# A change to a kernel

A Trainium2 kernel in raw Bass. Each change is traced through the code before it is run; then its result is given, and at the end why.

## The inputs

The reference program's inputs, by name, type and shape:

~~~text
x: float32 [12500, 128]
src: int32 [200000]
dst: int32 [200000]
edge_attr_4: float32 [200000, 4]
edge_weight: float32 [200000]
node_vec1: float32 [12500, 1]
L0_gnn_sc_ws: float32 [32, 32]
L0_gnn_sc_wv: float32 [32, 32]
L0_gnn_lin1_ws: float32 [32, 32]
L0_gnn_lin1_wv: float32 [32, 32]
L0_gnn_fc_w1: float32 [8, 64]
L0_gnn_fc_w2: float32 [64, 64]
L0_gnn_fc_w3: float32 [64, 128]
L0_gnn_lin2_ws: float32 [64, 32]
L0_gnn_lin2_wv: float32 [64, 32]
L0_gnn_alpha_w: float32 [64, 1]
~~~

## The kernel

This version passes the check below. Parts that the changes do not touch are left out, as marked.

~~~python
from contextlib import ExitStack
import numpy as np
import concourse.bass as bass
from concourse import mybir
F32 = mybir.dt.float32
I32 = mybir.dt.int32
ALU = mybir.AluOpType
ACT = mybir.ActivationFunctionType
AX_X = mybir.AxisListType.X
P = 128
NODES, DIM = 12500, 128
EDGES = 200000
MUL, RBF, HID = 32, 8, 64
CUTOFF = 6.0
EPS = 1e-5
TILES = 6
GROUP = TILES * P
SLOTS = 4
QUAD = SLOTS * GROUP
ITERS = EDGES // QUAD
assert EDGES - ITERS * QUAD <= GROUP
HALF = QUAD // 2
SEGS = 16
SEG = QUAD // SEGS
# ... lines 25 to 30 left out
PAIRS = TILES // 2
META = 5 * TILES
NO_NODE = 1 << 20
NBLK = -(-NODES // P)
NB = 4
STEPS = NBLK // NB
# ... lines 37 to 45 stand in the diff
TURN = float(np.nextafter(np.float32(2 * np.pi), np.float32(0)))
def at_least(eng, sem, value):
    if not isinstance(value, int) or value > 0:
        eng.wait_ge(sem, value)
# ... lines 50 to 56 stand in the diff
    def node_rows(table, step):
        return table[bass.ds(step * (NB * P), NB * P), :].rearrange("(b p) d -> p b d", p=P)
    def rest_rows(table, j):
        lo = (STEPS * NB + j) * P
# ... lines 61 to 68 left out
    def blocks(n):
        return NB if n < STEPS else REST
# ... lines 71 to 76 left out
    with ExitStack() as top:
        def sb(name, shape, dt=F32, ctx=top):
            return ctx.enter_context(nc.sbuf_tensor(name, shape, dt))
        agg = sb("agg", [P, (NBLK + 1) * COLS])
        skip = sb("skip", [P, NBLK * DIM])
        ident = sb("ident", [P, P])
        iota1 = sb("iota1", [P, P])
        sel_freq = sb("sel_freq", [SEGS, P])
        sel_one = sb("sel_one", [SEGS, P])
# ... lines 86 to 93 stand in the diff
        row1 = sb("row1", [P, GB, GROUP])
        win_lo = sb("win_lo", [P, GB])
        win_hi = sb("win_hi", [P, GB])
        at_lo = sb("at_lo", [P, GROUPS])
# ... lines 98 to 102 left out
        with ExitStack() as st:
            def s1(name, shape, dt=F32):
                return sb(name, shape, dt, st)
            def sem(name):
                return st.enter_context(nc.semaphore(name))
            XB, HB, OB = 6, 3, 3
# ... lines 109 to 111 left out
            mean_var = s1("mean_var", [P, XB, NB, 2])
            std = s1("std", [P, XB, NB])
            rstd = s1("rstd", [P, XB, NB])
            h = s1("h", [P, 2, NB, DIM])
            hT = s1("hT", [P, HB, NB * P])
# ... lines 117 to 125 stand in the diff
            freq = s1("freq", [SEGS, P])
# ... lines 127 to 150 left out
            psT = st.enter_context(nc.psum_tensor("psT", [P, 2, NB * P], F32))
# ... lines 152 to 154 left out
            x_in = [sem(f"x_in{b}") for b in range(XB)]
            lin_stored = [sem(f"lin_stored{b}") for b in range(OB)]
# ... lines 157 to 163 stand in the diff
            agg_zero, windows_set = sem("agg_zero"), sem("windows_set")
            bn_done, mean_ready, std_ready, rstd_ready, scale_set = (
                sem("bn_done"), sem("mean_ready"), sem("std_ready"), sem("rstd_ready"), sem("scale_set"))
            h_ready, transposed, hT_ready, lin_done, evacuated = (
                sem("h_ready"), sem("transposed"), sem("hT_ready"), sem("lin_done"), sem("evacuated"))
            attr_turned, attr_ready, w_sc_ready, const_step = (
                sem("attr_turned"), sem("attr_ready"), sem("w_sc_ready"), sem("const_step"))
            dst_real, row_and, row_ready, win_step, place_step = (
                sem("dst_real"), sem("row_and"), sem("row_ready"), sem("win_step"), sem("place_step"))
            diag_ready, spread, span_row = sem("diag_ready"), sem("spread"), sem("span_row")
            abs_ready, a_ready, turns_ready, rounded, frac_set, cos_ready, half_ready, cut_ready = (
# ... lines 175 to 183 stand in the diff
                    def load_x(n):
                        if n < STEPS:
                            sp.dma_start(xq[:, n % XB], node_rows(x, n)).then_inc(x_in[n % XB], 16)
                        else:
                            for r in range(REST):
# ... lines 189 to 203 stand in the diff
                    sp.dma_start(attr_raw[0:NBLK - 1, :], node_vec[0:(NBLK - 1) * P, :].rearrange("(b p) o -> b (p o)", p=P)).then_inc(attr_in, 16)
                    sp.dma_start(attr_raw[NBLK - 1:NBLK, 0:NODES - (NBLK - 1) * P],
                                 node_vec[(NBLK - 1) * P:, :].rearrange("(b p) o -> b (p o)", b=1)).then_inc(attr_in, 16)
# ... lines 207 to 218 left out
                    for u in range(SLOTS):
                        sp.dma_start(src_ix[:, u, :], src[edges(0, u)].rearrange("(p j) -> p j", j=TILES)).then_inc(first_src, 16)
# ... lines 221 to 228 stand in the diff
                        if n == 4:
# ... lines 230 to 237 left out
                    for b in range(OB):
                        sp.wait_ge(lin_stored[b], 16 * (len(range(b, STEPS, OB)) + (REST if b == STEPS % OB else 0)))
                    sp.wait_ge(cut_out, 16)
                @block.gpsimd
                def _(pool):
# ... lines 243 to 263 stand in the diff
                    pool.iota(part_i[:], pattern=[[0, 1]], base=0, channel_multiplier=1).then_inc(iotas, 1)
                    pool.iota(freq_i[:], pattern=[[0, SEGS], [1, RBF]], base=1, channel_multiplier=0).then_inc(iotas, 1)
                    pool.affine_select(out=sel_one[:], in_=sel_one[:], compare_op=ALU.is_ge, fill=0.0, base=0,
                                       pattern=[[1, P]], channel_multiplier=-RBF).then_inc(shaped, 1)
# ... lines 268 to 288 left out
                def _(act):
# ... lines 290 to 294 left out
                    def copy_hT(n):
                        if n <= STEPS:
                            act.wait_ge(transposed, n + 1)
# ... lines 298 to 304 stand in the diff
                        at_least(act, lin_stored[n % OB], 16 * (n // OB))
                        for k in range(blocks(n)):
# ... lines 307 to 328 stand in the diff
                            copy_hT(0)
                    for n in range(STEPS + 1):
# ... lines 331 to 337 left out
                        if n in (3, 5, 7):
                            b, rows = (n - 3) // 2, group_blocks()[(n - 3) // 2][1]
                            act.wait_ge(dst_in[b], 16)
                            act.activation(dst_f[0:rows, b, :], dst_i[0:rows, b, :], ACT.Copy).then_inc(dst_real, 1)
# ... lines 342 to 348 stand in the diff
                        if n <= STEPS:
                            pe.wait_ge(h_ready, n + 1)
                            at_least(pe, hT_ready, n - 1)
                            for k in range(blocks(n)):
                                last = pe.transpose(psT[:, n % 2, k * P:(k + 1) * P], h[:, n % 2, k, :], ident[:])
                            last.then_inc(transposed, 1)
                    def product(n):
                        pe.wait_ge(hT_ready, n + 1)
                        at_least(pe, evacuated, n - 1)
                        for k in range(blocks(n)):
# ... lines 359 to 365 stand in the diff
                        last.then_inc(spread, 1)
# ... lines 367 to 380 left out
                def _(dve):
# ... lines 382 to 424 left out
                    def places():
                        dve.wait_ge(spread, 1)
                        dve.tensor_copy(base_i[:], psW[:, 0:GROUPS]).then_inc(place_step, 1)
                        dve.wait_ge(place_step, 3)
                        dve.tensor_scalar(off_i[:], base_i[:], P - 1, None, ALU.bitwise_and).then_inc(place_step, 1)
                        dve.tensor_scalar(blk0_i[:], base_i[0:1, :], 7, None, ALU.logical_shift_right).then_inc(place_step, 1)
                        dve.wait_ge(place_step, 4)
                        dve.tensor_copy(at_hi[:], off_i[:]).then_inc(place_step, 1)
                        dve.wait_ge(place_step, 6)
                        dve.tensor_scalar(at_lo[:], at_hi[:], part_f[:, 0:1], None, ALU.is_le).then_inc(place_step, 1)
                        dve.tensor_scalar(at_hi[:], at_hi[:], part_f[:, 0:1], None, ALU.is_gt).then_inc(place_step, 1)
                        dve.tensor_scalar(blk_f[:], blk0_i[:], -1.0, None, ALU.add).then_inc(place_step, 1)
                        dve.wait_ge(span_row, 1)
                        dve.tensor_reduce(span_max[:], psA[0:1, 0:P], AX_X, ALU.max).then_inc(place_step, 1)
                        dve.wait_ge(place_step, 10)
                        dve.tensor_copy(span_i[:], span_max[:]).then_inc(place_step, 1)
                        dve.wait_ge(place_step, 11)
# ... lines 442 to 452 stand in the diff
                    means(0)
                    dve.tensor_scalar(harmonic_i[:], part_i[:], RBF - 1, None, ALU.bitwise_and).then_inc(const_step, 1)
# ... lines 455 to 462 left out
                    for n in range(2, STEPS + 1):
# ... lines 464 to 480 left out
                        if n in (10, 12, 14):
# ... lines 482 to 503 stand in the diff
                    dve.wait_ge(half_ready, 1)
# ... lines 505 to 508 left out
        with ExitStack() as st:
            def s2(name, shape, dt=F32):
                return sb(name, shape, dt, st)
            sems = []
            def sem(name):
                sems.append(st.enter_context(nc.semaphore(name)))
                return sems[-1]
            key_all = s2("key_all", [P, 2, GROUP])
            meta = s2("meta", [P, SLOTS, META])
# ... lines 518 to 525 stand in the diff
            one = s2("one", [P, 1])
            k_turn = s2("k_turn", [P, SEG])
            frac = s2("frac", [P, SEG])
            sine = s2("sine", [P, SEG])
# ... lines 530 to 536 stand in the diff
            w_s = s2("w_s", [P, TILES, MUL])
            msg = s2("msg", [P, 2, TILES, MSG])
            ps_rbf = st.enter_context(nc.psum_tensor("ps_rbf", [P, 2, 256], F32))
            ps_h1 = st.enter_context(nc.psum_tensor("ps_h1", [P, 2, 512], F32))
            ps_h2 = st.enter_context(nc.psum_tensor("ps_h2", [P, 512], F32))
            ps_w = st.enter_context(nc.psum_tensor("ps_w", [P, 8 * P], F32))
            ps_sums = st.enter_context(nc.psum_tensor("ps_sums", [P, 512], F32))
# ... lines 544 to 557 left out
            onehot_ready, lin_sh_ready, dot_ready = sem("onehot_ready"), sem("lin_sh_ready"), sem("dot_ready")
# ... lines 559 to 563 left out
            hT_landed, x_landed, sc_scaled, skip_ready = sem("hT_landed"), sem("x_landed"), sem("sc_scaled"), sem("skip_ready")
# ... lines 565 to 568 left out
            def ps_key(u):
                return ps_slot(u)[:, 4 * TILES:]
            def sh_vec(u):
                harm = ps_slot(u)[:, 0:4 * TILES].rearrange("p (t m) -> p t m", m=4)
                return harm[:, :, 1:4].unsqueeze(3).to_broadcast([P, TILES, 3, MUL])
            def lin_s(u):
# ... lines 575 to 582 stand in the diff
                return m[:, :, 0:MUL], m[:, :, MUL:2 * MUL], vec[:, :, :, 0, :], vec[:, :, :, 1, :]
            def spread_m(ap):
                return ap.unsqueeze(2).to_broadcast([P, TILES, 3, MUL])
            with nc.Fori(0, passes):
                with nc.Block() as block:
                    @block.sync
                    def _(sp):
# ... lines 590 to 595 left out
                        def load_aq(i):
                            for k, table in enumerate((a_table, cut_table)):
                                for half in range(2):
                                    lo = half * (SEGS // 2)
# ... lines 600 to 614 stand in the diff
                            sp.wait_ge(key_step, 3 + 2 * (b + 1))
# ... lines 616 to 623 left out
                        def body(i, share):
# ... lines 625 to 642 stand in the diff
                            sp.wait_ge(src_in[u], 16 * ITERS)
                            load_src(0, u)
                        sp.wait_ge(aq_in, 64 * (ITERS + 2))
                        for u in range(SLOTS):
# ... lines 647 to 654 stand in the diff
                            if not first:
# ... lines 656 to 672 left out
                    def _(pe):
# ... lines 674 to 692 left out
                        def layer3(i, u):
                            i, u = i + u // SLOTS, u % SLOTS
                            pe.wait_ge(h2_ready, i * UNITS + u + 1)
                            at_least(pe, w_read, i * SLOTS + u)
                            at_least(pe, agg_ready, i * SLOTS + u - 1)
                            cols = h2[:, u, :].rearrange("p (c j) -> p j c", j=PAIRS)
# ... lines 699 to 714 stand in the diff
                            n = i * SLOTS + u
                            pe.wait_ge(count_ready, n + 1)
                            pe.wait_ge(sumT_ready, n + 1)
# ... lines 718 to 727 stand in the diff
                        layer2(0, 0)
# ... lines 729 to 731 left out
                        def body(i, share=False, last=False):
                            for u in range(SLOTS):
                                if u == 0:
                                    spread_aq(i + 1)
                                if u > 0:
                                    node_layer(i, u - 1)
                                elif not isinstance(i, int) or i > 0:
# ... lines 739 to 754 stand in the diff
                        segment_sum(ITERS, 0)
                        node_layer(ITERS, 0)
                    @block.scalar
                    def _(act):
# ... lines 759 to 773 left out
                        def scale_lin(i, u):
# ... lines 775 to 779 left out
                            for j in range(TILES):
                                last = act.activation(lin_sh0[:, u % 2, j, :], lin_g[:, u, j, :], ACT.Copy, scale=meta[:, u, 4 * j:4 * j + 1])
                            last.then_inc(lin_sh0_ready, 1)
                        def copy_sums(i, u):
                            n = i * SLOTS + u
# ... lines 785 to 794 stand in the diff
                        silu1(0, 1)
# ... lines 796 to 800 left out
                        def body(i, share=False, last=False):
# ... lines 802 to 808 stand in the diff
                                    silu1(i, u + 3)
                                if not last or u + 2 <= SLOTS:
# ... lines 811 to 819 stand in the diff
                    @block.vector
                    def _(dve):
# ... lines 822 to 854 left out
                        def products(i, u):
# ... lines 856 to 858 left out
                            dve.wait_ge(gathered[u], 16 * TILES * (i + 1))
                            dve.wait_ge(meta_ready, i * SLOTS + u + 1)
                            dve.tensor_tensor(lin_sh[:], lin_v(u), sh_vec(u), ALU.mult).then_inc(lin_sh_ready, 1)
# ... lines 862 to 869 stand in the diff
                            n = i * SLOTS + u
                            o00, o11, o01, o10 = message(u)
                            scaled = lin_sh0[:, u % 2]
# ... lines 873 to 884 left out
                            dve.tensor_tensor(o01, spread_m(w_s[:]), sh_vec(u), ALU.mult).then_inc(msg_ready, 1)
# ... lines 886 to 902 stand in the diff
                            g = i * SLOTS + OFFSET[u] // GROUP
                            blk = dve.value_load(blk_i[0:1, bass.ds(g, 1)], min_val=0, max_val=NBLK - 1)
                            dve.wait_ge(l2_ready, n + 1)
# ... lines 906 to 920 left out
                        def body(i, share=False, last=False):
                            for u in range(SLOTS):
                                n = i * SLOTS + u
                                if u > 0:
                                    earlier = (i, u - 1)
                                else:
                                    earlier = None if isinstance(i, int) and i == 0 else (i - 1, SLOTS - 1)
                                late(i + (u + 1) // SLOTS, (u + 1) % SLOTS, earlier)
                                counts(i + (u + 1) // SLOTS, (u + 1) % SLOTS)
                                if u == 0:
                                    fractions(i + 1)
                                if not last or u < SLOTS - 1:
                                    products(i + (u + 2) // SLOTS, (u + 2) % SLOTS)
# ... lines 934 to 947 stand in the diff
                        accumulate(ITERS, 0)
                assert [s.num for s in sems] == list(range(sems[0].num, sems[0].num + len(sems)))
                nc.sync.sem_clear(range(sems[0].num, sems[0].num + len(sems)))
                nc.all_engine_barrier()
        with ExitStack() as st:
            def s3(name, shape, dt=F32):
# ... lines 954 to 972 stand in the diff
                    for n in range(STEPS):
                        sp.wait_ge(low_ready, n + 1)
                        sp.wait_ge(high_ready, n + 1)
# ... lines 976 to 981 left out
                def _(dve):
# ... lines 983 to 990 left out
                    dve.tensor_tensor(gain[:], alpha[:], scale[:], ALU.mult).then_inc(gain_ready, 1)
                    dve.wait_ge(gain_ready, 1)
# ... lines 993 to 1000 stand in the diff
                    act.wait_ge(pre_ready, 1)
# ... lines 1002 to 1016 stand in the diff
# ... lines 1017 to 1036 left out
~~~

## The check

Each version is built for the chip and then run in the instruction-level simulator with its race detector on. The run must end, and the outputs must be finite and agree with the reference within bounds. A version can fail by a data race, a semaphore race, a deadlock, NaN or inf, wrong values, a read of memory that it has not written, or a refusal by the build. The simulator fills memory that was never written with NaN and refuses most reads of bytes that still belong to an earlier tile.

## Change 1, to the kernel above

~~~diff
--- before.py
+++ after.py
@@ -37,9 +37,8 @@
 REST = NBLK - STEPS * NB
 REST_ROWS = [min(P, NODES - (STEPS * NB + j) * P) for j in range(REST)]
 MSG = 8 * MUL
-PAIRED = NBLK // 2
-assert NBLK == 2 * PAIRED and REST == 2
-ALPHA, COUNT, COLS = DIM, DIM + 1, DIM + 2
+assert REST == 2 and NB == 4
+ALPHA, COUNT, COLS = 0, DIM + 1, DIM + 2
 TINY = 2e-5
 FAR = 65536.0
 ROUND = 1.5 * 2 ** 23
@@ -50,7 +49,7 @@
 def gnn_kernel(nc, x, src, dst, sh, dist, node_vec, sc_ws, sc_wv, lin1_ws, lin1_wv,
                fc_w1, fc_w2, fc_w3, lin2_ws, lin2_wv, alpha_w, out):
     lin_table = nc.dram_tensor("lin_table", [NODES, DIM], F32, kind="Internal").ap()
-    hT_table = nc.dram_tensor("hT_table", [PAIRED, P, 2 * P], F32, kind="Internal").ap()
+    hT_table = nc.dram_tensor("hT_table", [STEPS + 1, P, NB * P], F32, kind="Internal").ap()
     a_table = nc.dram_tensor("a_table", [EDGES_PAD], F32, kind="Internal").ap()
     cut_table = nc.dram_tensor("cut_table", [EDGES_PAD], F32, kind="Internal").ap()
     key_table = nc.dram_tensor("key_table", [GROUPS * GROUP], F32, kind="Internal").ap()
@@ -86,8 +85,8 @@
         w1 = sb("w1", [P, SEGS // 2, P])
         w2 = sb("w2", [P, P])
         w3 = sb("w3", [P, 2, P])
-        w_lin2 = sb("w_lin2", [P, 2, DIM + 1])
         w_sc = sb("w_sc", [P, DIM])
+        w_lin2 = sb("w_lin2", [P, 2, 1 + HID])
         row_scale = sb("row_scale", [P, NBLK])
         attr_lin2 = sb("attr_lin2", [P, NBLK])
         dst_f = sb("dst_f", [P, GB, GROUP])
@@ -117,9 +116,7 @@
             lin_out = s1("lin_out", [P, OB, NB, DIM])
             w_lin1 = s1("w_lin1", [P, DIM])
             w_sc_m = s1("w_sc_m", [P, DIM])
-            wv_in = s1("wv_in", [P, MUL])
             eps = s1("eps", [P, 1])
-            zero = s1("zero", [P, 1])
             ones = s1("ones", [P, P])
             iota_i = s1("iota_i", [P, P], I32)
             freq_i = s1("freq_i", [SEGS, P], I32)
@@ -157,7 +154,7 @@
             hT_stored = [sem(f"hT_stored{b}") for b in range(HB)]
             dst_in = [sem(f"dst_in{b}") for b in range(GB)]
             dist_in, attr_in, first_src = sem("dist_in"), sem("attr_in"), sem("first_src")
-            w_lin1_in, w_sc_in, wv_landed, w_edges_in = sem("w_lin1_in"), sem("w_sc_in"), sem("wv_landed"), sem("w_edges_in")
+            w_lin1_in, w_edges_in = sem("w_lin1_in"), sem("w_edges_in")
             a_out, cut_out = sem("a_out"), sem("cut_out")
             attr_zeroed, weights_zeroed, filled, shaped, iotas = (
                 sem("attr_zeroed"), sem("weights_zeroed"), sem("filled"), sem("shaped"), sem("iotas"))
@@ -175,9 +172,8 @@
                 sem("abs_ready"), sem("a_ready"), sem("turns_ready"), sem("rounded"), sem("frac_set"), sem("cos_ready"),
                 sem("half_ready"), sem("cut_ready"))
             AGG = (NBLK + 1) * COLS
-            CLEAR_POOL = AGG * 2 // 5
-            CLEAR_ACT = AGG - AGG // 4
-            PIECES = 6
+            CLEAR_POOL = AGG * 3 // 4
+            PIECES = 16
             with nc.Block() as block:
                 @block.sync
                 def _(sp):
@@ -189,15 +185,33 @@
                                 sp.dma_start(xq[0:REST_ROWS[r], n % XB, r], rest_rows(x, r)).then_inc(x_in[n % XB], 16)
                     def store(n):
                         sp.wait_ge(hT_ready, n + 1)
-                        pairs = blocks(n) // 2
-                        sp.dma_start(hT_table[2 * n:2 * n + pairs].rearrange("h p c -> p h c"),
-                                     hT[:, n % HB, 0:blocks(n) * P].rearrange("p (h c) -> p h c", h=pairs)).then_inc(hT_stored[n % HB], 16)
+                        cols = slice(0, blocks(n) * P)
+                        sp.dma_start(hT_table[n, :, cols], hT[:, n % HB, cols]).then_inc(hT_stored[n % HB], 16)
                         sp.wait_ge(evacuated, n + 1)
                         if n < STEPS:
                             sp.dma_start(node_rows(lin_table, n), lin_out[:, n % OB]).then_inc(lin_stored[n % OB], 16)
                         else:
                             for r in range(REST):
                                 sp.dma_start(rest_rows(lin_table, r), lin_out[0:REST_ROWS[r], n % OB, r]).then_inc(lin_stored[n % OB], 16)
+                    def load_weights(n):
+                        if n < 2 * RBF:
+                            half, q = n // (SEGS // 2), n % (SEGS // 2)
+                            sp.dma_start(w1[n * RBF:(n + 1) * RBF, q, half * HID:(half + 1) * HID], fc_w1).then_inc(w_edges_in, 16)
+                        if n < 2:
+                            rows = slice(n * HID, (n + 1) * HID)
+                            sp.dma_start(w2[rows, rows], fc_w2).then_inc(w_edges_in, 16)
+                            sp.dma_start(w3[rows, n, :], fc_w3).then_inc(w_edges_in, 16)
+                        if n == 2:
+                            sp.dma_start(w_sc_m[0:MUL, 0:MUL], sc_ws).then_inc(w_edges_in, 16)
+                            sp.dma_start(w_lin2[0:HID, 0, 1:1 + MUL], lin2_ws).then_inc(w_edges_in, 16)
+                            sp.dma_start(w_lin2[0:HID, 0, 0:1], alpha_w).then_inc(w_edges_in, 16)
+                        if 3 <= n < 6:
+                            m = n - 3
+                            lo = (m + 1) * MUL
+                            sp.dma_start(w_sc_m[MUL + m:DIM:3, lo:lo + MUL], sc_wv).then_inc(w_edges_in, 16)
+                            rows = slice(HID, P) if m != 1 else slice(0, HID)
+                            lo = (1 + MUL, 0, MUL)[m]
+                            sp.dma_start(w_lin2[rows, (m + 1) // 2, lo:lo + MUL], lin2_wv).then_inc(w_edges_in, 16)
                     load_x(0)
                     load_x(1)
                     sp.wait_ge(attr_zeroed, 1)
@@ -221,8 +235,10 @@
                     for n in range(2):
                         sp.wait_ge(h_ready, n + 1)
                         load_x(n + XB)
+                    sp.wait_ge(weights_zeroed, 6)
                     for n in range(STEPS + 1):
                         store(n)
+                        load_weights(n)
                         if n + 2 + XB <= STEPS:
                             sp.wait_ge(h_ready, n + 3)
                             load_x(n + 2 + XB)
@@ -243,21 +259,19 @@
                     def normalize(n):
                         pool.wait_ge(mean_ready, n + 1)
                         at_least(pool, transposed, n - 1)
-                        for k in range(blocks(n)):
-                            last = pool.tensor_scalar(h[:, n % 2, k, :], xq[:, n % XB, k, :], mean_var[:, n % XB, k, 0:1], 0.0,
-                                                      ALU.subtract, ALU.max)
-                        last.then_inc(h_ready, 1)
+                        k = blocks(n)
+                        mean = mean_var[:, n % XB, 0:k, 0].unsqueeze(2).to_broadcast([P, k, DIM])
+                        pool.tensor_tensor(h[:, n % 2, 0:k, :], xq[:, n % XB, 0:k, :], mean, ALU.subtract).then_inc(h_ready, 1)
                     def rows(b):
                         n = group_blocks()[b][1]
                         pool.wait_ge(row_and, b + 1)
                         pool.tensor_scalar(row1[0:n, b, :], dst_i[0:n, b, :], 1.0, None, ALU.add).then_inc(row_ready, 1)
                     pool.memset(attr_raw[:], 0.0).then_inc(attr_zeroed, 1)
-                    pool.memset(zero[:], 0.0).then_inc(filled, 1)
                     pool.memset(eps[:], EPS).then_inc(filled, 1)
                     pool.memset(ident[:], 0.0).then_inc(filled, 1)
                     pool.memset(sel_one[:], 1.0).then_inc(filled, 1)
                     pool.memset(ones[:], 1.0).then_inc(filled, 1)
-                    pool.wait_ge(filled, 4)
+                    pool.wait_ge(filled, 2)
                     pool.affine_select(out=ident[:], in_=ident[:], compare_op=ALU.not_equal, fill=1.0, base=0,
                                        pattern=[[-1, P]], channel_multiplier=1).then_inc(shaped, 1)
                     pool.iota(iota_i[:], pattern=[[1, P]], base=1, channel_multiplier=0).then_inc(iotas, 1)
@@ -298,7 +312,7 @@
                             if n >= HB:
                                 act.wait_ge(lin_done, n - HB + 1)
                                 act.wait_ge(hT_stored[n % HB], 16 * (n // HB))
-                            act.activation(hT[:, n % HB, 0:blocks(n) * P], psT[:, n % 2, 0:blocks(n) * P], ACT.Copy).then_inc(hT_ready, 1)
+                            act.activation(hT[:, n % HB, 0:blocks(n) * P], psT[:, n % 2, 0:blocks(n) * P], ACT.Relu).then_inc(hT_ready, 1)
                     def evacuate(n):
                         act.wait_ge(lin_done, n + 1)
                         act.wait_ge(scale_set, n + 1)
@@ -307,22 +321,7 @@
                             blk = n * NB + k
                             last = act.activation(lin_out[:, n % OB, k, :], psN[:, n % 2, k, :], ACT.Copy, scale=row_scale[:, blk:blk + 1])
                         last.then_inc(evacuated, 1)
-                    act.wait_ge(weights_zeroed, 6)
-                    act.dma_start(w_sc_m[0:MUL, 0:MUL], sc_ws).then_inc(w_sc_in, 16)
-                    for m in range(3):
-                        lo = (m + 1) * MUL
-                        act.dma_start(w_sc_m[MUL + m:DIM:3, lo:lo + MUL], sc_wv).then_inc(w_sc_in, 16)
-                    for half in range(2):
-                        rows = slice(half * HID, (half + 1) * HID)
-                        act.dma_start(wv_in[rows, :], lin2_wv).then_inc(wv_landed, 16)
-                        act.dma_start(w2[rows, rows], fc_w2).then_inc(w_edges_in, 16)
-                        act.dma_start(w3[rows, half, :], fc_w3).then_inc(w_edges_in, 16)
-                    act.dma_start(w_lin2[0:HID, 0, 0:MUL], lin2_ws).then_inc(w_edges_in, 16)
-                    act.dma_start(w_lin2[0:HID, 0, DIM:], alpha_w).then_inc(w_edges_in, 16)
-                    for s in range(SEGS):
-                        half, q = s // (SEGS // 2), s % (SEGS // 2)
-                        act.dma_start(w1[s * RBF:(s + 1) * RBF, q, half * HID:(half + 1) * HID], fc_w1).then_inc(w_edges_in, 16)
-                    act.wait_ge(filled, 2)
+                    act.wait_ge(filled, 1)
                     for n in range(AHEAD):
                         sqrt(n)
                         if n == 1:
@@ -342,7 +341,6 @@
                         if n == STEPS - AHEAD:
                             act.wait_ge(frac_set, 1)
                             act.activation(turns[:], turns[:], ACT.Sin, scale=-TURN).then_inc(cos_ready, 1)
-                    act.activation(agg[:, CLEAR_POOL:CLEAR_ACT], zero[:].to_broadcast([P, CLEAR_ACT - CLEAR_POOL]), ACT.Copy).then_inc(agg_zero, 1)
                 @block.tensor
                 def _(pe):
                     def turn(n):
@@ -359,7 +357,7 @@
                             last = pe.matmul(psN[:, n % 2, k, :], hT[:, n % HB, k * P:(k + 1) * P], w_lin1[:], start=True, stop=True)
                         last.then_inc(lin_done, 1)
                     def spread_windows():
-                        pe.wait_ge(filled, 5)
+                        pe.wait_ge(filled, 4)
                         pe.wait_ge(diag_ready, GB)
                         for b, n in group_blocks():
                             last = pe.matmul(psW[:, b * P:b * P + n], ones[0:n, :], base_diag[0:n, b, 0:n], start=True, stop=True)
@@ -442,11 +440,9 @@
                         dve.tensor_scalar(more_i[:], span_i[:], 7, None, ALU.logical_shift_right).then_inc(place_step, 1)
                         dve.wait_ge(place_step, 12)
                         dve.tensor_scalar(passes_i[:], more_i[:], 1.0, None, ALU.add).then_inc(place_step, 1)
-                    def by_m(t):
-                        return t.rearrange("p (c m) -> p m c", m=3)
                     for w in (w_lin1, w_sc_m, w1, w2, w_lin2, w3):
                         dve.memset(w[:], 0.0).then_inc(weights_zeroed, 1)
-                    dve.memset(agg[:, CLEAR_ACT:], 0.0).then_inc(agg_zero, 1)
+                    dve.memset(agg[:, CLEAR_POOL:], 0.0).then_inc(agg_zero, 1)
                     stats(0)
                     dve.wait_ge(iotas, 3)
                     dve.tensor_copy(part_f[:], part_i[:]).then_inc(const_step, 1)
@@ -482,22 +478,18 @@
                             windows((n - 10) // 2)
                         if n == 15:
                             widest_span()
+                        if n == 20:
+                            places()
                         if n == 17:
                             dve.wait_ge(rounded, 1)
                             dve.scalar_tensor_tensor(out=turns[:], in0=d_abs[:], scalar=ROUND, in1=turns[:],
                                                      op0=ALU.subtract, op1=ALU.subtract).then_inc(frac_set, 1)
                     factor(STEPS)
                     scale(STEPS)
-                    places()
-                    dve.wait_ge(w_sc_in, 16 * 4)
+                    dve.wait_ge(w_edges_in, 16 * (SEGS + 13))
                     dve.tensor_copy(w_sc[:, 0:MUL], w_sc_m[:, 0:MUL]).then_inc(w_sc_ready, 1)
-                    dve.tensor_copy(by_m(w_sc[:, MUL:]), w_sc_m[:, MUL:].rearrange("p (m c) -> p m c", m=3)).then_inc(w_sc_ready, 1)
-                    dve.wait_ge(wv_landed, 16 * 2)
-                    dve.wait_ge(weights_zeroed, 5)
-                    for c, half, m in ((0, 1, 0), (1, 0, 1), (1, 1, 2)):
-                        rows = slice(half * HID, (half + 1) * HID)
-                        dve.tensor_copy(by_m(w_lin2[rows, c, MUL:DIM])[:, m, :], wv_in[rows, :]).then_inc(w_sc_ready, 1)
-                    dve.wait_ge(w_edges_in, 16 * (SEGS + 6))
+                    dve.tensor_copy(w_sc[:, MUL:].rearrange("p (c m) -> p m c", m=3),
+                                    w_sc_m[:, MUL:].rearrange("p (m c) -> p m c", m=3)).then_inc(w_sc_ready, 1)
                     dve.wait_ge(const_step, 7)
                     dve.tensor_scalar(w1[:], w1[:], per_harmonic[:, 0:1], float(CUTOFF / np.pi), ALU.mult, ALU.mult).then_inc(const_step, 1)
                     dve.tensor_scalar(w3[:], w3[:], float(HID ** -0.5), None, ALU.mult).then_inc(const_step, 1)
@@ -518,8 +510,8 @@
             lin_g = s2("lin_g", [P, SLOTS, TILES, DIM])
             aq = s2("aq", [SEGS, 2, SEG])
             quot = s2("quot", [SEGS, SEG])
-            hT_in = s2("hT_in", [P, 2 * P])
-            x_in = s2("x_in", [P, 2, DIM])
+            hT_in = s2("hT_in", [P, NB * P])
+            x_in = s2("x_in", [P, NB, DIM])
             scaled = s2("scaled", [P, 2, DIM])
             edge_count = s2("edge_count", [P, 2, P])
             sumT = s2("sumT", [P, 2, MSG])
@@ -530,7 +522,7 @@
             rbf = s2("rbf", [P, SEG])
             h1 = s2("h1", [P, 2, UNIT])
             h2 = s2("h2", [P, SLOTS, UNIT])
-            onehot = s2("onehot", [P, 2, TILES, P])
+            onehot = s2("onehot", [P, 2, P, TILES])
             lin_sh = s2("lin_sh", [P, TILES, 3, MUL])
             dot = s2("dot", [P, TILES, MUL])
             lin_sh0 = s2("lin_sh0", [P, 2, TILES, DIM])
@@ -575,8 +567,9 @@
                 return lin_g[:, u, :, 0:MUL]
             def lin_v(u):
                 return lin_g[:, u, :, MUL:].rearrange("p t (m c) -> p t m c", m=3)
-            SHARE = PAIRED - 1
             REST_X = 16 * REST
+            def skips(i):
+                return 2 * i + 1
             def message(u):
                 m = msg[:, u % 2]
                 vec = m[:, :, 2 * MUL:MSG].rearrange("p t (m o c) -> p t m o c", m=3, o=2)
@@ -600,15 +593,15 @@
                                     sp.dma_start(aq[lo:lo + SEGS // 2, k, :],
                                                  table[bass.ds(i * HALF + half * (EDGES_PAD // 2), HALF)].rearrange(
                                                      "(s c) -> s c", c=SEG)).then_inc(aq_in, 16)
-                        def load_rest_pair():
-                            sp.dma_start(hT_in[:], hT_table[SHARE]).then_inc(hT_landed, 16)
+                        def load_rest():
+                            sp.dma_start(hT_in[:, 0:REST * P], hT_table[STEPS, :, 0:REST * P]).then_inc(hT_landed, 16)
                             for r in range(REST):
                                 sp.dma_start(x_in[0:REST_ROWS[r], r], rest_rows(x, r)).then_inc(x_landed, 16)
-                        def load_pair(p):
-                            sp.dma_start(hT_in[:], hT_table[bass.ds(p, 1)].rearrange("o p c -> p (o c)")).then_inc(hT_landed, 16)
-                            sp.dma_start(x_in[:], x[bass.ds(p * (2 * P), 2 * P), :].rearrange("(b p) d -> p b d", p=P)).then_inc(x_landed, 16)
+                        def load_step(n):
+                            sp.dma_start(hT_in[:], hT_table[bass.ds(n, 1)].rearrange("o p c -> p (o c)")).then_inc(hT_landed, 16)
+                            sp.dma_start(x_in[:], node_rows(x, n)).then_inc(x_landed, 16)
                         load_aq(0)
-                        load_rest_pair()
+                        load_rest()
                         for u in range(SLOTS):
                             load_harm(0, u)
                         for b, n in group_blocks():
@@ -625,18 +618,19 @@
                             for u in range(SLOTS):
                                 sp.wait_ge(gathered[u], 16 * TILES * (i + 1))
                                 load_src(i + 1, u)
-                                if u == 1:
+                                if u == 0:
                                     sp.wait_ge(rbf_spread, i + 2)
                                     load_aq(i + 2)
                                 sp.wait_ge(msg_ready, i * SLOTS + u + 1)
                                 load_key(i + 1, u)
                                 load_harm(i + 1, u)
                                 if u == 3 and share:
-                                    sp.wait_ge(skip_ready, i + 1)
-                                    load_pair(i)
-                        with sp.Fori(0, SHARE) as i:
+                                    sp.wait_ge(skip_ready, skips(i))
+                                    load_step(i)
+                        body(0, share=True)
+                        with sp.Fori(1, STEPS) as i:
                             body(i, share=True)
-                        with sp.Fori(SHARE, ITERS) as i:
+                        with sp.Fori(STEPS, ITERS) as i:
                             body(i, share=False)
                         sp.wait_ge(gathered[0], 16 * TILES * (ITERS + 1))
                         for u in range(SLOTS):
@@ -647,8 +641,8 @@
                             sp.wait_ge(src_in[u], 16 * (ITERS + 1))
                             sp.wait_ge(key_in[u], 16 * (ITERS + 1))
                             sp.wait_ge(harm_in[u], 16 * (ITERS + 1))
-                        sp.wait_ge(hT_landed, 16 * PAIRED)
-                        sp.wait_ge(x_landed, REST_X + 16 * SHARE)
+                        sp.wait_ge(hT_landed, 16 * (STEPS + 1))
+                        sp.wait_ge(x_landed, REST_X + 16 * STEPS)
                     @block.gpsimd
                     def _(pool):
                         def gather(i, u, first=False):
@@ -699,16 +693,17 @@
                             for j in range(PAIRS):
                                 mm = pe.matmul(ps_w[:, 2 * j * P:(2 * j + 2) * P], cols[:, j, :], w3[:], start=True, stop=True)
                             mm.then_inc(w_ready, 1)
-                        def segment_sum(i, u, skip_pair=None):
+                        def segment_sum(i, u, half=None):
                             n = i * SLOTS + u
-                            if skip_pair is not None:
-                                pe.wait_ge(hT_landed, 16 * (skip_pair + 1))
+                            if half is not None:
+                                pe.wait_ge(hT_landed, 16 * (i + 1))
                                 for b in range(2):
-                                    pe.matmul(ps_sc[:, b * P:(b + 1) * P], hT_in[:, b * P:(b + 1) * P], w_sc[:], start=True, stop=True)
+                                    lo = (2 * half + b) * P
+                                    pe.matmul(ps_sc[:, b * P:(b + 1) * P], hT_in[:, lo:lo + P], w_sc[:], start=True, stop=True)
                             pe.wait_ge(msg_ready, n + 1)
                             for c in range(2):
                                 for j in range(TILES):
-                                    mm = pe.matmul(ps_sumT[:, c * P:(c + 1) * P], msg[:, u % 2, j, c * P:(c + 1) * P], onehot[:, u % 2, j, :],
+                                    mm = pe.matmul(ps_sumT[:, c * P:(c + 1) * P], msg[:, u % 2, j, c * P:(c + 1) * P], onehot[:, u % 2, :, j],
                                                    start=(j == 0), stop=(j == TILES - 1))
                             mm.then_inc(sums_ready, 1)
                         def node_layer(i, u):
@@ -718,10 +713,8 @@
                             pe.wait_ge(w_read, min(n + 2, ITERS * SLOTS + 1) if isinstance(n, int) else n + 2)
                             pe.wait_ge(agg_ready, n + 1)
                             pe.matmul(ps_l2[:, COUNT:COLS], edge_count[:, u % 2, :], one[:], start=True, stop=True)
-                            for c in range(2):
-                                mm = pe.matmul(ps_l2[:, 0:COUNT], sumT[:, u % 2, c * P:(c + 1) * P], w_lin2[:, c, :],
-                                               start=(c == 0), stop=(c == 1))
-                            mm.then_inc(l2_ready, 1)
+                            pe.matmul(ps_l2[:, 0:1 + HID], sumT[:, u % 2, 0:P], w_lin2[:, 0, :], start=True, stop=True)
+                            pe.matmul(ps_l2[:, 1 + HID:COUNT], sumT[:, u % 2, P:], w_lin2[:, 1, 0:HID], start=True, stop=True).then_inc(l2_ready, 1)
                         spread_aq(0)
                         layer1(0, 0)
                         layer1(0, 1)
@@ -739,16 +732,20 @@
                                     node_layer(i - 1, SLOTS - 1)
                                 layer3(i, u + 1)
                                 if u == 2 and share:
-                                    pe.wait_ge(sc_scaled, i + 1)
-                                segment_sum(i, u, skip_pair=i if share and u == 1 else None)
+                                    pe.wait_ge(sc_scaled, skips(i))
+                                if u == 0 and share and (not isinstance(i, int) or i > 0):
+                                    pe.wait_ge(sc_scaled, skips(i) - 1)
+                                whole = share and (not isinstance(i, int) or i > 0)
+                                segment_sum(i, u, half=0 if share and u == 1 else 1 if whole and u == 3 else None)
                                 if not last or u + 3 <= SLOTS:
                                     layer1(i, u + 3)
                                 if not last or u + 2 <= SLOTS:
                                     layer2(i, u + 2)
                         body(0, share=True)
-                        with pe.Fori(1, PAIRED) as i:
+                        with pe.Fori(1, STEPS + 1) as i:
                             body(i, share=True)
-                        with pe.Fori(PAIRED, ITERS - 1) as i:
+                        pe.wait_ge(sc_scaled, skips(STEPS) + 1)
+                        with pe.Fori(STEPS + 1, ITERS - 1) as i:
                             body(i)
                         body(ITERS - 1, last=True)
                         node_layer(ITERS - 1, SLOTS - 1)
@@ -785,10 +782,11 @@
                             act.wait_ge(sums_ready, n + 1)
                             at_least(act, l2_ready, n - 1)
                             act.activation(sumT[:, u % 2, :], ps_sumT, ACT.Copy).then_inc(sumT_ready, 1)
-                        def scale_sc(k, p):
-                            at_least(act, skip_ready, k)
+                        def scale_sc(i, half):
+                            at_least(act, skip_ready, skips(i) + half - 1)
                             for b in range(2):
-                                last = act.activation(scaled[:, b, :], ps_sc[:, b * P:(b + 1) * P], ACT.Copy, scale=row_scale[:, bass.ds(2 * p + b, 1)])
+                                blk = i * NB + (2 * half + b - NB) if not isinstance(i, int) else STEPS * NB + b
+                                last = act.activation(scaled[:, b, :], ps_sc[:, b * P:(b + 1) * P], ACT.Copy, scale=row_scale[:, bass.ds(blk, 1)])
                             last.then_inc(sc_scaled, 1)
                         sines(0)
                         silu1(0, 0)
@@ -802,7 +800,9 @@
                             for u in range(SLOTS):
                                 copy_sums(i, u)
                                 if share and u == 1:
-                                    scale_sc(i, SHARE if isinstance(i, int) else i - 1)
+                                    scale_sc(i, 0)
+                                if share and u == 3 and not isinstance(i, int):
+                                    scale_sc(i, 1)
                                 if u == 0:
                                     sines(i + 1)
                                 if not last or u + 3 <= SLOTS:
@@ -811,9 +811,9 @@
                                     silu2(i, u + 2)
                                     scale_lin(i, u + 2)
                         body(0, share=True)
-                        with act.Fori(1, PAIRED) as i:
+                        with act.Fori(1, STEPS + 1) as i:
                             body(i, share=True)
-                        with act.Fori(PAIRED, ITERS - 1) as i:
+                        with act.Fori(STEPS + 1, ITERS - 1) as i:
                             body(i)
                         body(ITERS - 1, last=True)
                         copy_sums(ITERS, 0)
@@ -862,8 +862,8 @@
                         def columns(i, u):
                             n = i * SLOTS + u
                             at_least(dve, sums_ready, n - 1)
-                            dve.tensor_tensor(onehot[:, u % 2], iota1[:].unsqueeze(1).to_broadcast([P, TILES, P]),
-                                              ps_key(u).unsqueeze(2).to_broadcast([P, TILES, P]), ALU.is_equal).then_inc(onehot_ready, 1)
+                            dve.tensor_tensor(onehot[:, u % 2], iota1[:].unsqueeze(2).to_broadcast([P, P, TILES]),
+                                              ps_key(u).unsqueeze(1).to_broadcast([P, P, TILES]), ALU.is_equal).then_inc(onehot_ready, 1)
                             dve.wait_ge(lin_sh_ready, n + 1)
                             dve.tensor_reduce(dot[:], lin_sh[:].rearrange("p t m c -> p t c m"), AX_X, ALU.add).then_inc(dot_ready, 1)
                         def late(i, u, earlier=None):
@@ -886,17 +886,17 @@
                         def counts(i, u):
                             n = i * SLOTS + u
                             dve.wait_ge(onehot_ready, n + 1)
-                            dve.tensor_reduce(edge_count[:, u % 2, :], onehot[:, u % 2].rearrange("p t k -> p k t"), AX_X, ALU.add).then_inc(count_ready, 1)
-                        def skip_sum(k, p):
-                            dve.wait_ge(sc_scaled, k + 1)
-                            dve.wait_ge(x_landed, REST_X + 16 * k)
-                            if isinstance(p, int):
-                                for b in range(2):
-                                    blk, rows = 2 * p + b, slice(0, REST_ROWS[b])
-                                    last = dve.tensor_tensor(skip[rows, blk * DIM:(blk + 1) * DIM], scaled[rows, b, :], x_in[rows, b, :], ALU.add)
+                            dve.tensor_reduce(edge_count[:, u % 2, :], onehot[:, u % 2], AX_X, ALU.add).then_inc(count_ready, 1)
+                        def skip_sum(i, half):
+                            dve.wait_ge(sc_scaled, skips(i) + half)
+                            dve.wait_ge(x_landed, REST_X + 16 * i)
+                            if isinstance(i, int):
+                                for b in range(REST):
+                                    lo, rows = (STEPS * NB + b) * DIM, slice(0, REST_ROWS[b])
+                                    last = dve.tensor_tensor(skip[rows, lo:lo + DIM], scaled[rows, b, :], x_in[rows, b, :], ALU.add)
                             else:
-                                last = dve.tensor_tensor(skip[:, bass.ds(p * (2 * DIM), 2 * DIM)], scaled[:].rearrange("p b d -> p (b d)"),
-                                                         x_in[:].rearrange("p b d -> p (b d)"), ALU.add)
+                                last = dve.tensor_tensor(skip[:, bass.ds((i * NB + (2 * half - NB)) * DIM, 2 * DIM)], scaled[:].rearrange("p b d -> p (b d)"),
+                                                         x_in[:, 2 * half:2 * half + 2, :].rearrange("p b d -> p (b d)"), ALU.add)
                             last.then_inc(skip_ready, 1)
                         def accumulate(i, u):
                             n = i * SLOTS + u
@@ -934,14 +934,16 @@
                                     columns(i + (u + 2) // SLOTS, (u + 2) % SLOTS)
                                 if u == 0:
                                     basis(i + 1)
-                                if u == 2 and share:
-                                    skip_sum(i, SHARE if isinstance(i, int) else i - 1)
-                                if u == 3 and not last:
+                                if u == 1 and share:
+                                    skip_sum(i, 0)
+                                if u == 3 and share and not isinstance(i, int):
+                                    skip_sum(i, 1)
+                                if u == 1 and not last:
                                     quotient(i + 2)
                         body(0, share=True)
-                        with dve.Fori(1, PAIRED) as i:
+                        with dve.Fori(1, STEPS + 1) as i:
                             body(i, share=True)
-                        with dve.Fori(PAIRED, ITERS - 1) as i:
+                        with dve.Fori(STEPS + 1, ITERS - 1) as i:
                             body(i)
                         body(ITERS - 1, last=True)
                         accumulate(ITERS - 1, SLOTS - 1)
@@ -954,19 +956,27 @@
                 return sb(name, shape, dt, st)
             def sem(name):
                 return st.enter_context(nc.semaphore(name))
-            ON_DVE = 3
+            ON_DVE = 2
             count = s3("count", [P, NBLK])
             inv = s3("inv", [P, NBLK])
             scale = s3("scale", [P, NBLK])
             pre = s3("pre", [P, NBLK])
             alpha = s3("alpha", [P, NBLK])
             gain = s3("gain", [P, NBLK])
-            grown = s3("grown", [P, 2, DIM])
+            grown = s3("grown", [P, 2, NB - ON_DVE, DIM])
             at_least_one, inv_ready, scale_ready, pre_ready = sem("at_least_one"), sem("inv_ready"), sem("scale_ready"), sem("pre_ready")
             alpha_ready, gain_ready, grown_ready = sem("alpha_ready"), sem("gain_ready"), sem("grown_ready")
             low_ready, high_ready, out_stored = sem("low_ready"), sem("high_ready"), sem("out_stored")
             whole = agg[:, 0:NBLK * COLS].rearrange("p (b c) -> p b c", c=COLS)
             result = skip[:].rearrange("p (b c) -> p b c", c=DIM)
+            def by_parts(t):
+                if len(t.shape) == 2:
+                    return t[:, 0:MUL], t[:, MUL:].rearrange("p (m c) -> p m c", m=3)
+                return t[:, :, 0:MUL], t[:, :, MUL:].rearrange("p b (m c) -> p b m c", m=3)
+            def in_parts(t):
+                if len(t.shape) == 2:
+                    return t[:, 0:MUL], t[:, MUL:].rearrange("p (c m) -> p m c", m=3)
+                return t[:, :, 0:MUL], t[:, :, MUL:].rearrange("p b (c m) -> p b m c", m=3)
             with nc.Block() as block:
                 @block.sync
                 def _(sp):
@@ -993,8 +1003,10 @@
                     for n in range(STEPS + 1):
                         for j in range(min(ON_DVE, blocks(n))):
                             blk, rows = n * NB + j, slice(0, P if n < STEPS else REST_ROWS[j])
-                            last = dve.scalar_tensor_tensor(out=result[rows, blk, :], in0=whole[rows, blk, 0:DIM], scalar=gain[rows, blk:blk + 1],
-                                                            in1=result[rows, blk, :], op0=ALU.mult, op1=ALU.add)
+                            for part in range(2):
+                                last = dve.scalar_tensor_tensor(out=in_parts(result[rows, blk, :])[part], in0=by_parts(whole[rows, blk, 1:COUNT])[part],
+                                                                scalar=gain[rows, blk:blk + 1], in1=in_parts(result[rows, blk, :])[part],
+                                                                op0=ALU.mult, op1=ALU.add)
                         last.then_inc(low_ready, 1)
                 @block.scalar
                 def _(act):
@@ -1002,15 +1014,19 @@
                     act.activation(alpha[:], pre[:], ACT.Tanh).then_inc(alpha_ready, 1)
                     act.wait_ge(gain_ready, 1)
                     for n in range(STEPS):
-                        blk = n * NB + ON_DVE
                         at_least(act, high_ready, n - 1)
-                        act.activation(grown[:, n % 2, :], whole[:, blk, 0:DIM], ACT.Copy, scale=gain[:, blk:blk + 1]).then_inc(grown_ready, 1)
+                        for j in range(ON_DVE, NB):
+                            blk = n * NB + j
+                            last = act.activation(grown[:, n % 2, j - ON_DVE, :], whole[:, blk, 1:COUNT], ACT.Copy, scale=gain[:, blk:blk + 1])
+                        last.then_inc(grown_ready, 1)
                 @block.gpsimd
                 def _(pool):
                     for n in range(STEPS):
-                        blk = n * NB + ON_DVE
+                        rows = result[:, n * NB + ON_DVE:(n + 1) * NB, :]
                         pool.wait_ge(grown_ready, n + 1)
-                        pool.tensor_tensor(result[:, blk, :], grown[:, n % 2, :], result[:, blk, :], ALU.add).then_inc(high_ready, 1)
+                        for part in range(2):
+                            last = pool.tensor_tensor(in_parts(rows)[part], by_parts(grown[:, n % 2])[part], in_parts(rows)[part], ALU.add)
+                        last.then_inc(high_ready, 1)
 def kernel(x, src, dst, edge_attr_4, edge_weight, node_vec1, L0_gnn_sc_ws, L0_gnn_sc_wv, L0_gnn_lin1_ws, L0_gnn_lin1_wv,
            L0_gnn_fc_w1, L0_gnn_fc_w2, L0_gnn_fc_w3, L0_gnn_lin2_ws, L0_gnn_lin2_wv, L0_gnn_alpha_w):
     import concourse.bacc as bacc
~~~

### Trace

1. Hunks in order.
 - Constants: ALPHA moves to column 0; COUNT=129 and COLS=130 stay. hT_table becomes [25, P, 512].
 - w_lin2 shrinks to 65 columns. `wv_in` and `zero` are dropped, and so are w_sc_in and wv_landed.
 - CLEAR_POOL and PIECES change; the Scalar part of the agg clear is dropped.
 - Sync `store`; new `load_weights`; a wait on weights_zeroed.
 - Pool: normalize as a broadcast subtract; one fewer fill; wait on `filled` lowered to 2.
 - Scalar: Relu on hT; weight DMAs removed; `filled` wait 1. PE: `filled` wait 4.
 - DVE: clear range, `places()` at n == 20, weight waits.
 - Main loop: hT_in and x_in double; onehot transposed; `skips`; half-step skip work on Sync, PE, Scalar and DVE; node_layer column split; quotient moved.
 - Final block: ON_DVE=2, reordered result parts.

2. Constants: NBLK=98, STEPS=24, REST=2, REST_ROWS=[128, 84], ITERS=65. The new assert holds. `store(24)` writes 256 columns of hT_table[24], and `load_rest` reads `0:REST * P`, the same 256. Steps 0..23 write and read all 512. The table agrees with its reader.

3. Weight DMAs: n<16 gives 16 of w1, n<2 gives 4, n==2 gives 3, n=3..5 gives 6. The sum is 29, which is SEGS+13, so `dve.wait_ge(w_edges_in, 16 * (SEGS + 13))` waits for every increment. The six memsets precede them through `sp.wait_ge(weights_zeroed, 6)`. This closes.

4. lin2 layout: the sums hold 64 scalar rows, then 64 rows for each m. Chunk 0 gives alpha in column 0, scalars in 1..32, m=0 in 33..64. Chunk 1 gives m=1 in 65..96 and m=2 in 97..128. `ps_l2[:, 1 + HID:COUNT]` is 64 wide and w_lin2[:, 1, 0:64] matches. The three start=True matmuls use disjoint columns and none accumulates. The Trainium skill's PSUM page says that a start clears written-bits and not data, so earlier columns stay.

5. Relu replaces the Pool max: relu after a transpose equals relu before it. The Pool subtract has SBUF operands only, which suits an engine without PSUM access. This closes.

6. `filled` now counts eps, ident, sel_one, ones. Scalar waits 1 for eps: right. PE waits 4 for ones: right. Pool waits 2, which covers eps and ident. Then `affine_select(out=sel_one[:], in_=sel_one[:]...)` reads sel_one, the third fill. Lines 264 to 267 are printed and carry no wait. The passing code waited 4, which did cover sel_one. Is this a race? Both instructions run on Pool over the same partitions. The Trainium skill's GPSIMD page names the hazard as a read of partitions that a different core wrote; here each core rereads its own 16 partitions. On that page the chip result is right, but whether the detector accepts an own-engine read without a wait is not shown. A possible fault, left open.

7. agg clear: AGG=12870, CLEAR_POOL=9652, PIECES=16. 9652/16 is not whole, and the piece loop is in lines left out. The DVE clears from 9652 up. Nothing to conclude.

8. `places()` at n == 20 waits for `spread` and `span_row`. Where PE issues these lies in lines left out, so that order cannot be settled.

9. Skip counters, `skips(i)` = 2i+1. Increments of sc_scaled: in body(0), Scalar calls `scale_sc(0, 0)` at u == 1. The u == 3 call needs `not isinstance(i, int)`, so it is skipped. After trip 0, sc_scaled=1. Each of trips 1..24 adds 2: after trip 1 it is 3, after trip 12 it is 25, after trip 24 it is 49. skip_ready follows the same counts on DVE.

10. Trip 0 waits: PE at u == 2 waits sc_scaled ≥ 1, met. `scale_sc(0, 0)` waits skip_ready ≥ 0, no wait. `skip_sum(0, 0)` waits sc_scaled ≥ 1, met. Sync `load_step(0)` waits skip_ready ≥ 1, met.

11. Trip 1 on PE, u == 0: `pe.wait_ge(sc_scaled, skips(i) - 1)` is ≥ 2, but the counter stands at 1. The next increment is Scalar's `scale_sc(1, 0)` at u == 1, after `copy_sums(1, 0)` and `copy_sums(1, 1)`. copy_sums has `act.wait_ge(sums_ready, n + 1)`. For (1, 0) that is n=4, so sums_ready ≥ 5. PE has issued four segment sums in trip 0, and the fifth, `segment_sum(i, u, ...)` for (1, 0), stands after the blocked wait. PE waits for Scalar, and Scalar waits for PE.

12. Could another instruction raise sc_scaled? The printed increments are only `last.then_inc(sc_scaled, 1)` in scale_sc, and its calls are both printed in `body`. Does the Fori start give a Python int? The code itself distinguishes body(0) from Fori bodies by isinstance, and an int there would remove more increments, not add any. The semaphores are cleared at the end of a pass, so no larger count carries over.

13. A second sign: `scale_sc(1, 0)` waits skip_ready ≥ skips(1)-1 = 2 while only 1 exists, and `skip_sum(1, 0)` waits sc_scaled ≥ 3 where half 0 brings it to 2. The tail `pe.wait_ge(sc_scaled, skips(STEPS) + 1)` asks for 50, and the total is 49. The counts would fit two increments in trip 0, which the code does not make.

14. Remaining places. onehot is [P, TILES] innermost in the write, in the matmul slice `[:, u % 2, :, j]` and in the reduce; they agree. In the final block, columns 1:COUNT are 128 wide, and `in_parts` interleaves (c m) as out wants. Pool adds from SBUF to SBUF. w_sc still reorders to (c m), agreeing with that layout.

15. Weighing. The cycle in step 11 is met on every schedule, in the second trip of the main loop. The sel_one read of step 6 comes earlier in the run, but is only a fault if the detector demands a wait between two Pool instructions on the same partitions. The certain fault ranks first: a hang is forecast, with a data race at sel_one as the alternative.

Verdict before the run: it deadlocks (chance of passing: 3 in 100).

### Result

The version failed with a data race.

~~~text
RaceCondition: Single-core race (core 0)
READ(sel_one) without proper synchronization with prior op WRITE(sel_one) which is Pool instruction #8, but this READ is only synchronized with Pool instructions through #7.
Prior Instruction I-262 :  PL Memset out=[dt.float32@sel_one_set:[[128, 16], [1, 128]]] mode=Const constant=1065353216  update:S[filled]++1
Current Instruction I-271 :  PL TensorScalarAffineSelect out=[dt.float32@sel_one_set:[[128, 16], [1, 128]]] in=[R[Pool_zero], dt.float32@sel_one_set:[[128, 16], [1, 128]]] base=0 pattern=[[1, 128]] channel_multiplier=-8 compare_op=AluOpType.is_ge fill_value=nan  update:S[shaped]++1
~~~

## Trying a fix

Step 6: I-262, Pool #8, is the third fill, yet the lowered wait covers two, hence "through #7". I-271 needs 3. The same slip, thresholds out of step with increments, is step 11's: `skips` must give 1, then 2i, while Sync's reload needs all 2i+1.

~~~diff
--- before.py
+++ after.py
@@ -272,5 +272,5 @@
                     pool.memset(sel_one[:], 1.0).then_inc(filled, 1)
                     pool.memset(ones[:], 1.0).then_inc(filled, 1)
-                    pool.wait_ge(filled, 2)
+                    pool.wait_ge(filled, 3)
                     pool.affine_select(out=ident[:], in_=ident[:], compare_op=ALU.not_equal, fill=1.0, base=0,
                                        pattern=[[-1, P]], channel_multiplier=1).then_inc(shaped, 1)
@@ -570,5 +570,5 @@
             REST_X = 16 * REST
             def skips(i):
-                return 2 * i + 1
+                return max(2 * i, 1) if isinstance(i, int) else 2 * i
             def message(u):
                 m = msg[:, u % 2]
@@ -626,5 +626,5 @@
                                 load_harm(i + 1, u)
                                 if u == 3 and share:
-                                    sp.wait_ge(skip_ready, skips(i))
+                                    sp.wait_ge(skip_ready, 2 * i + 1)
                                     load_step(i)
                         body(0, share=True)
~~~

A count of 3 includes the fill of sel_one, and ones remains outside it. In trip i from 1 on, half 0 brings each skip counter to 2i and half 1 to 2i+1; PE's tail then asks for 49, the total. Sync reloads only after both halves. The risk lies in left-out lines: the moved places(), the clearing loop and the PSUM bank that ps_sc occupies may hide another fault. Chance of passing: 66 in 100.

The patched version passed the check.

The pass confirms that the three hunks together suffice in the simulator; the patched version was not run on a chip. It cures the race, and by the printed counts the hang too, but no run tested either alone. The wait of 3 holds the `ident` select until the `sel_one` fill is done, as the wait of 4 did before the change. Sync's `2 * i + 1` is the value it already had. The forecast's risks in left-out lines were guesses, and none failed the check.

## Why change 1 failed

The deciding rule is in the message: a Pool read needs a wait that reaches the Pool write of the same bytes, or an explicit drain between them, even on one queue. Before the change, a wait for 4 of `zero`, `eps`, `ident` and `sel_one` supplied it. Removing `zero` lowers that count by one; the change lowered it by two.

The hang has its own rule: a wait must not ask for an increment that can come only after the waiting engine moves on. Steps 9 to 13 count it, though the run stopped at the race and never reached it.

Harm from the race on a chip is unclear. Both instructions cover the same 16 partitions from the same start, so one Q7 core writes and reads them. The Trainium skill's GPSIMD page names the stale read for partitions that a different core wrote.

The trace in hindsight. Step 6 found the exact pair and that the old wait of 4 covered `sel_one`, then left it open by asking whether two cores touch the partitions. That tests the chip's hazard, not the race detector's rule. Its statement that on that page the chip result is right also goes too far, since a warning about different cores is no assurance for a read by the same core. Step 15 then ranked the fault as only possible, although this setup code runs before the main loop. The fill order with the count of 2 was enough to rank it first.

The hang in steps 9 to 13 recounts correctly, but no run showed it, since the race stopped the run first. In the patched version `skips(1)` is 2, so `pe.wait_ge(sc_scaled, skips(i) - 1)` asks for 1 in trip 1, which trip 0 supplies.

To carry over. When a fill is removed from a counted sequence, recount which fill each lowered wait reaches and match it to every later read, reads on the same Pool queue included. Rank a race in setup code ahead of a hang in a later loop.
